# A change to a kernel

A Trainium2 kernel in raw Bass. Each change is traced through the code before it is run; then its result is given, and at the end why.

## The inputs

The reference program's inputs, by name, type and shape:

~~~text
x: float32 [8, 128, 256]
ctx_512: float32 [8, 128, 64]
L0_attn_in_proj_w: float32 [1024, 256]
L0_attn_conv_w: float32 [512, 4]
L0_attn_x_proj_w: float32 [160, 512]
L0_attn_dt_proj_w: float32 [512, 128]
L0_attn_dt_proj_b: float32 [512]
L0_attn_A_log: float32 [512, 16]
L0_attn_D: float32 [512]
L0_attn_out_proj_w: float32 [256, 512]
L0_xattn_Wq: float32 [2048, 256]
L0_xattn_w_kc_q: float32 [16, 128, 192]
L0_xattn_w_kc_kv: float32 [16, 128, 64]
L0_xattn_W_qr: float32 [16, 192, 64]
L0_xattn_W_kr: float32 [16, 64, 64]
L0_xattn_Wo: float32 [256, 2048]
L0_ffn_w_up: float32 [512, 256]
L0_ffn_w_down: float32 [256, 512]
~~~

## The kernel

This version passes the check below. Parts that the changes do not touch are left out, as marked.

~~~python
from contextlib import ExitStack
import numpy as np
import concourse.bass as bass
from concourse import mybir
F32 = mybir.dt.float32
BF16 = mybir.dt.bfloat16
ALU = mybir.AluOpType
ACT = mybir.ActivationFunctionType
AX = mybir.AxisListType
P = 128
T = 8
DM = 256
DI = 512
NST = 16
CONV = 4
RANK = 128
NH = 16
DQ = 192
HQ = DQ // 2
DC = 64
FF = 512
TOK = T * P
KM = DM // P
CI = DI // P
SA = 2
AG = NST // SA
# ... lines 27 to 33 stand in the diff
LN_EPS = 1e-5
Q_EPS = 1e-5
# ... lines 36 to 38 left out
LOG1P = ((-1.0091787944050354, 1.054368620450876), (0.085037870813565, 1.8093737199472424),
         (1.4305584042100898, 1.6479691307745081), (2.329466771417105, 0.6592544967069442))
def need(eng, sem, count):
    if isinstance(count, int) and count <= 0:
        return
# ... lines 44 to 50 stand in the diff
        def sem(name):
            return stack.enter_context(nc.semaphore(name))
        ps = stack.enter_context(nc.psum_tensor("ps", [P, 8, 512], F32))
        Mw = sb("Mw", [P, KM, 2, NH * HQ])
        Nw = sb("Nw", [P, G, 2, 4, P])
# ... lines 56 to 69 stand in the diff
        yT = sb("yT", [P, CI, P])
        x_t = sb("x_t", [P, DM])
        zs_t = sb("zs_t", [P, DI])
        ud_t = sb("ud_t", [P, DI])
        x1 = sb("x1", [P, DM])
# ... lines 75 to 81 stand in the diff
        fsum, wsc, rws = small[:, 0:2], small[:, 2:4], small[:, 4:6]
        neghalf = small[:, 6:7]
# ... lines 84 to 87 left out
        rsum = small[:, 36:40]
        qmax, qinv, deq = small[:, 40:41], small[:, 41:42], small[:, 43:44]
# ... lines 90 to 121 stand in the diff
        dA = reg_b[:, 8192:12288].rearrange("p (b n d) -> p b n d", b=RING, n=SA)
        delta_r = reg_c[:, 0:4096].rearrange("p (t d) -> p t d", t=T)
        du_r = reg_c[:, 4096:8192].rearrange("p (t d) -> p t d", t=T)
# ... lines 125 to 146 left out
        hT = carve(512).rearrange("p (k n) -> p k n", k=FF // P)
        x3 = carve(256)
# ... lines 149 to 168 stand in the diff
        st_x = sem("st_x"); st_z = sem("st_z"); st_u = sem("st_u")
        y2_s = sem("y2_s")
        op_s = sem("op_s"); ln1 = sem("ln1"); rs1 = sem("rs1"); x1_s = sem("x1_s")
        x1Tm = sem("x1Tm"); x1Te = sem("x1Te"); x1_out = sem("x1_out")
        ld_rope = sem("ld_rope"); ld_had = sem("ld_had")
# ... lines 174 to 180 left out
        t9m = sem("t9m"); t9e = sem("t9e"); t10m = sem("t10m"); q2c = sem("q2c"); q2_s = sem("q2_s")
        t11m = sem("t11m"); t11e = sem("t11e"); xr_s = sem("xr_s")
        t12m = sem("t12m"); ln3 = sem("ln3"); rs3 = sem("rs3")
        x3_s = sem("x3_s"); out_s = sem("out_s"); deq_s = sem("deq_s")
# ... lines 185 to 197 stand in the diff
        for kind, c in jobs:
            who = "act" if kind in by_act else "dve"
            tally[who] += 1
            freed[(kind, c)] = (who, tally[who])
        def pair(job):
# ... lines 203 to 212 stand in the diff
        @block.sync
# ... lines 214 to 259 stand in the diff
                need(sp, y2_s, t)
                sp.dma_start(zs_t[:, :], zs_dram[t]).then_inc(st_z, 16)
                need(sp, op_s, t)
                sp.dma_start(x_t[:, :].rearrange("p (k n) -> p k n", k=KM), x_tiles[t]).then_inc(st_x, 16)
# ... lines 264 to 274 stand in the diff
            sp.dma_start(had_s, had).then_inc(ld_had, 16)
            store_x1(T - 1)
# ... lines 277 to 292 left out
        def _(pe):
            def mm(o, l, r, start=True, stop=True):
                return pe.matmul(o, l, r, start=start, stop=stop)
            waited = set()
            def once(s, n):
                if (s.name, n) not in waited:
                    waited.add((s.name, n))
                    pe.wait_ge(s, n)
            for j, job in enumerate(jobs):
                kind, c = job
# ... lines 303 to 306 left out
                of = flat(job)
# ... lines 308 to 328 left out
                elif kind == "BCT":
                    pe.wait_ge(dve_free, freed[("BC", 0)][1])
                    once(ld["consts"], 16)
# ... lines 332 to 392 stand in the diff
                                 skip_group_check=True)
# ... lines 394 to 399 left out
            def state_sum(slot, count, last_state):
                pe.wait_ge(hc_s, count)
                for c in range(CI):
                    last = turn_onto(Y[:, c * P:(c + 1) * P], hc[:, slot, c * P:(c + 1) * P], False, last_state)
                last.then_inc(y_s, 1)
# ... lines 405 to 410 stand in the diff
                for k in range(KM):
                    last = turn_onto(ps[:, 6, k * P:(k + 1) * P], x_t[:, k * P:(k + 1) * P], False, True)
                last.then_inc(op_s, 1)
# ... lines 414 to 433 stand in the diff
                    pe.wait_ge(x1Te, t + 1)
                need(pe, ropem, k)
                for ab in range(2):
                    for c in range(QC):
                        col = (QC * g + c) * P
# ... lines 439 to 576 left out
        @block.scalar
# ... lines 578 to 589 stand in the diff
                take(("Z", p))
# ... lines 591 to 676 stand in the diff
                    if n >= BEHIND:
# ... lines 678 to 687 stand in the diff
            def take_q(k, g):
                act.wait_ge(qmm, k + 1)
                need(act, smm, k - 1)
                act.activation(qk[:, g % 2].rearrange("p i n -> p (i n)"), ps[:, 2, 0:256], ACT.Copy).then_inc(qev, 1)
            def soft(k, g):
                act.wait_ge(mx, k + 1)
                need(act, ptm, k - 1)
                for h in range(HG):
                    last = act.activation(prob[:, g % 2, h, :], scores_of[:, h % 2, h // 2, :], ACT.Exp,
                                          bias=negm[:, g % 2, h:h + 1], accum_out=sums[:, g % 2, h:h + 1])
# ... lines 698 to 758 left out
        def _(pool):
            for i, (a, _) in enumerate(LOG1P):
                pool.memset(shift[:, i:i + 1], -a)
            pool.memset(neghalf, -0.5).then_inc(cst, 1)
# ... lines 763 to 769 stand in the diff
            hd = DC // 2
            cos = rkv_s[:, 0:1, :].to_broadcast([P, T, DC])
            pool.tensor_tensor(kv_rows[:, :, :], ctx_s, cos, ALU.mult).then_inc(kvp, 1)
# ... lines 773 to 775 left out
            pool.tensor_tensor(v[:, :, hd:DC], ctx_s[:, :, 0:hd],
                               rkv_s[:, 1:2, hd:DC].to_broadcast([P, T, hd]), ALU.mult).then_inc(kvp, 1)
            pool.wait_ge(kvp, 3)
            pool.tensor_tensor(kv_rows[:, :, :], kv_rows[:, :, :], v, ALU.add).then_inc(kvp, 1)
# ... lines 780 to 802 stand in the diff
                                   Abc[:, g * SA:(g + 1) * SA, :], ALU.mult).then_inc(arg_s, 1)
# ... lines 804 to 812 stand in the diff
            with pool.Fori(2, T) as t:
# ... lines 814 to 821 left out
            def keep_x2(t):
                pool.wait_ge(x2_s, t + 1)
                need(pool, ln3, 4 * t - 3)
                pool.sem_inc(pool_passed, 1)
                pool.tensor_copy(x2, x2_new).then_inc(xr_s, 1)
            def step_kv(t):
                need(pool, cxm, G * t)
# ... lines 829 to 834 stand in the diff
            def slots(t, proj, merge, ff):
# ... lines 836 to 855 left out
        def _(dve):
            def take(job):
                dve.wait_ge(pe_job, pos[job] + 1)
# ... lines 859 to 876 left out
            dve.tensor_reduce(fsum[:, 1:2], wdn_raw, AX.X, ALU.add, apply_absolute_value=True).then_inc(ffs, 1)
            take(("FF", 0))
            dve.tensor_scalar(wsc, flat(("FF", 0))[:, 0:2], 1.0 / (FF * DM), Q_EPS, ALU.mult,
                              ALU.max).then_inc(dve_free, 1)
# ... lines 881 to 941 stand in the diff
                return bc[:, bass.ds(t, 1), n:n + 1].rearrange("p t n -> p (t n)")
            def state_decay(t, n):
                dve.wait_ge(da_s, NST * (t - 1) + n + 1)
# ... lines 945 to 978 left out
            def scan_step(t):
                state_decay(t, 0)
                for n in range(NST):
                    if n < NST - 1:
                        state_decay(t, n + 1)
                    state_add(t, n)
                    if n == 3:
                        gate(t - 1)
                    elif n == 9:
                        norm1_stats(t - 1)
                    elif n == 11:
                        norm1(t - 1)
# ... lines 991 to 1102 left out
    return (np.repeat(np.sin(f), 2, axis=-1).astype(np.float32),
            np.repeat(np.cos(f), 2, axis=-1).astype(np.float32))
# ... lines 1105 to 1112 left out
def _constants():
# ... lines 1114 to 1116 left out
    rope_q = np.stack([np.stack([pick(cos[:, :HQ]), pick(cos[:, HQ:])], 1),
# ... lines 1118 to 1120 left out
    return {
        "ident_c": np.eye(P, dtype=np.float32),
# ... lines 1123 to 1128 stand in the diff
    from concourse.bass_utils import run_bass_kernel_spmd
# ... lines 1130 to 1133 left out
    cols = lambda v: c(v.reshape(CI, P).T)
    arrays = {
        "x_fm": _tiles(x.reshape(TOK, DM).T),
        "x_tiles": c(x.transpose(0, 2, 1).reshape(T, KM, P, P).transpose(0, 2, 1, 3)),
        "wx": _tiles(w_in[:DI].T),
        "wz": _tiles(w_in[DI:].T),
# ... lines 1140 to 1146 stand in the diff
        "w_q": _tiles(a["L0_xattn_Wq"]),
        "w_kcq": c(a["L0_xattn_w_kc_q"].transpose(1, 0, 2)),
# ... lines 1149 to 1151 left out
        "w_o": _tiles(a["L0_xattn_Wo"].T),
        "ctx_kv": c(a["ctx_512"].transpose(1, 0, 2)),
        "w_up": c(_tiles(a["L0_ffn_w_up"].T).reshape(P, -1)),
        "w_dn": c(_tiles(a["L0_ffn_w_down"].T).reshape(P, -1)),
        **_constants(),
    }
    nc = bacc.Bacc("TRN2", target_bir_lowering=False, num_devices=1)
    args = [nc.dram_tensor(n, v.shape, F32, kind="ExternalInput").ap() for n, v in arrays.items()]
# ... lines 1160 to 1165 stand in the diff
~~~

## The check

Each version is built for the chip and then run in the instruction-level simulator with its race detector on. The run must end, and the outputs must be finite and agree with the reference within bounds. A version can fail by a data race, a semaphore race, a deadlock, NaN or inf, wrong values, a read of memory that it has not written, or a refusal by the build. The simulator fills memory that was never written with NaN and refuses most reads of bytes that still belong to an earlier tile.

## Change 1, to the kernel above

~~~diff
--- before.py
+++ after.py
@@ -27,7 +27,10 @@
 NA = 4
 RING = 4
 WRING = 4
+MRING = 2 * (DM + DQ)
 BEHIND = 3
+PE_SIDE = (0, 4, 8, 10)
+ACT_SIDE = (5, 9, 13, 15)
 G = 4
 HG = NH // G
 QC = HG * HQ // P
@@ -44,7 +47,7 @@
     eng.wait_ge(sem, count)
 def decoder_layer(nc, x_fm, x_tiles, wx, wz, conv_w, w_xp, w_dt, b_dt, a_log, d_skip, w_out,
                   w_q, w_kcq, w_qr, w_kr, w_kckv, w_o, ctx_kv, w_up, w_dn,
-                  ident_c, rope_q, rope_kv, had, out, zs_dram, ud_dram, x1_dram):
+                  ident_c, rope_q, rope_kv, had, zeros, out, zs_dram, ud_dram, x1_dram, a_dram):
     with ExitStack() as stack:
         def sb(name, shape, dt=F32):
             return stack.enter_context(nc.sbuf_tensor(name, shape, dt))
@@ -56,14 +59,13 @@
         Pw = sb("Pw", [P, NH // 2, DM])
         ident = sb("ident", [P, P])
         identb = sb("identb", [P, P], BF16)
-        ones = sb("ones", [P, P])
         wupq = sb("wupq", [P, KM, FF], BF16)
         wdnq = sb("wdnq", [P, FF // P, DM], BF16)
         kvT = sb("kvT", [P, T, P])
         kv_rows = sb("kv_rows", [P, T, DC])
         x1T = sb("x1T", [P, KM, TOK])
         w_out_s = sb("w_out_s", [P, CI, DM])
-        reg_a = sb("reg_a", [P, 9216])
+        reg_a = sb("reg_a", [P, 8192])
         reg_b = sb("reg_b", [P, 12288])
         reg_c = sb("reg_c", [P, 8192])
         hc = sb("hc", [P, WRING, DI])
@@ -75,7 +77,7 @@
         bc = sb("bc", [P, T, 2 * NST])
         cb_n = sb("cb_n", [P, NST])
         convw_s = sb("convw_s", [P, CI, CONV])
-        bdt_s = sb("bdt_s", [P, CI])
+        mring = sb("mring", [P, 2, MRING])
         dsk_s = sb("dsk_s", [P, CI])
         rkv_s = sb("rkv_s", [P, 2, DC])
         small = sb("small", [P, 64])
@@ -90,32 +92,34 @@
         qmax2, qinv2, deq2 = small[:, 44:45], small[:, 45:46], small[:, 47:48]
         stats2, aggr2 = small[:, 48:54], small[:, 54:56]
         cb0 = small[:, 62:63]
+        spare = small[:, 63:64]
         veps2, rstd2 = small[:, 56:57], small[:, 57:58]
         shift = small[:, 58:62]
-        wq_s = reg_a[:, 0:4096].rearrange("p (h m) -> p h m", h=NH)
-        kcq_s = reg_a[:, 4096:7168].rearrange("p (h q) -> p h q", h=NH)
-        wqr_s = reg_a[:, 0:3072]
-        wkr_s = reg_a[:, 3072:4096]
-        wo_s = reg_a[:, 4096:8192].rearrange("p (h m) -> p h m", h=NH)
-        kckv_s = reg_a[:, 8192:9216]
+        mw_flat = Mw[:, :, :, :].rearrange("p k a n -> p (k a n)")
+        nw_flat = Nw[:, :, :, :, :].rearrange("p g a c n -> p (g a c n)")
+        pw_flat = Pw[:, :, :].rearrange("p a m -> p (a m)")
+        wo_s = mw_flat[:, 0:4096].rearrange("p (h m) -> p h m", h=NH)
+        kckv_s = mw_flat[:, 4096:5120]
+        wqr_s = mw_flat[0:DC, 0:3072]
+        wkr_s = mw_flat[0:DC, 3072:4096]
+        kvdup = mw_flat[:, 5120:6144].rearrange("p (t n) -> p t n", t=T)
         U = reg_b[:, 0:4096].rearrange("p (c n) -> p c n", c=CI)
-        E = reg_b[:, 4096:8192].rearrange("p (c n) -> p c n", c=CI)
-        RX = reg_b[:, 8192:12288].rearrange("p (c n) -> p c n", c=CI)
-        xT = reg_c[:, 0:2048].rearrange("p (k n) -> p k n", k=KM)
-        wx_s = reg_c[:, 2048:3072].rearrange("p (k n) -> p k n", k=KM)
-        wz_s = reg_c[:, 3072:4096].rearrange("p (k n) -> p k n", k=KM)
-        dtr = reg_c[:, 4096:5120]
-        wxp_s = reg_c[:, 5120:5760].rearrange("p (c n) -> p c n", c=CI)
-        zs_st = reg_c[:, 6144:8192].rearrange("p (b n) -> p b n", b=2)
+        E = reg_b[:, 4096:6144].rearrange("p (s n) -> p s n", s=2)
+        ud_st = reg_b[:, 8192:10240].rearrange("p (s n) -> p s n", s=2)
+        squares = [reg_b[:, o:o + 1024] for o in (6144, 7168, 10240, 11264)]
+        xT = nw_flat[:, 0:2048].rearrange("p (k n) -> p k n", k=KM)
+        wx_s = nw_flat[:, 2048:3072].rearrange("p (k n) -> p k n", k=KM)
+        wz_s = nw_flat[:, 3072:4096].rearrange("p (k n) -> p k n", k=KM)
+        dtr = pw_flat[:, 0:1024]
+        wxp_s = pw_flat[:, 1024:1664].rearrange("p (c n) -> p c n", c=CI)
+        zs_st = x1T[:, :, :]
+        bdt_bc = mring[:, 0:1, 0:DI]
+        ones = x1[:, 0:P]
+        a_c = x1[:, P:P + NST * DI // P]
         wdt_s = zs_t[:, :]
         bcT = x_t[:, :]
         diag_d = ud_t[:, :].rearrange("p (c n) -> p c n", c=CI)
-        squares = [x1T[:, 0, :], x1T[:, 1, :]] + [
-            Pw[:, 4 * i:4 * i + 4, :].rearrange("p a m -> p (a m)") for i in range(2)]
-        ud_st = Nw[:, :, :, :, :].rearrange("p g a c n -> p (g a c n)").rearrange(
-            "p (c t n) -> p c t n", c=CI, t=T)
         wup_raw, wdn_raw = kvT[:, :, :].rearrange("p t n -> p (t n)"), hc[:, 2:4, :].rearrange("p s d -> p (s d)")
-        kvdup = hc[:, 0:2, :].rearrange("p s d -> p (s d)").rearrange("p (t n) -> p t n", t=T)
         ctx_s = yT[:, :, :].rearrange("p c n -> p (c n)").rearrange("p (t d) -> p t d", t=T)
         Abc = reg_a[:, 0:NST * DI].rearrange("p (n d) -> p n d", n=NST)
         H = reg_b[:, 0:NST * DI].rearrange("p (n d) -> p n d", n=NST)
@@ -149,20 +153,20 @@
         xh = carve(256)
         qb16 = carve(256).bitcast(BF16)
         qT16 = carve(256).bitcast(BF16).rearrange("p (k n) -> p k n", k=FF // P)
-        names = ("xT xT2 wx wz small1 xp a1 a2 a3 ffw ctx consts wout abc0 abc1 abc2 abc3").split()
+        names = ("xT xT2 wx wz convw dsk bdt alog xp wqr wo ffw ctx consts wout zero abc0 abc1 abc2 abc3 m0 m1").split()
         ld = {n: sem("ld_" + n) for n in names}
         pe_job = sem("pe_job")
         act_free = sem("act_free")
         dve_free = sem("dve_free")
         tap3 = sem("tap3"); conv_s = sem("conv_s"); silu_s = sem("silu_s")
-        abs_s = sem("abs_s"); exp_s = sem("exp_s")
+        abs_s = sem("abs_s"); exp_s = sem("exp_s"); ae_s = sem("ae_s"); a_out = sem("a_out")
         soft_s = sem("soft_s"); sqr_s = sem("sqr_s")
-        delta_s = sem("delta_s"); du_s = sem("du_s"); diagd_s = sem("diagd_s")
-        z_out = [sem(f"z_out{i}") for i in range(2)]; ud_out = sem("ud_out")
+        delta_s = sem("delta_s"); diagd_s = sem("diagd_s")
+        z_out = [sem(f"z_out{i}") for i in range(2)]; ud_out = [sem(f"ud_out{i}") for i in range(2)]
+        side_m = sem("side_m"); side_e = sem("side_e")
         kvp = sem("kvp"); kv_ready = sem("kv_ready")
-        nzero = sem("nzero"); wzero = sem("wzero"); cst = sem("cst")
+        cst = sem("cst")
         ffs = sem("ffs"); ffq = sem("ffq")
-        abc_s = sem("abc_s")
         dve_passed = sem("dve_passed"); pool_passed = sem("pool_passed"); act_passed = sem("act_passed")
         arg_s = sem("arg_s"); da_s = sem("da_s"); dah_s = sem("dah_s"); h_s = sem("h_s")
         cb_s = sem("cb_s"); hc_s = sem("hc_s"); y_s = sem("y_s"); udm = sem("udm")
@@ -185,13 +189,13 @@
         lev_s = sem("lev_s"); lev2_s = sem("lev2_s"); xh_s = sem("xh_s")
         def row(kind, *cs):
             return [(kind, c) for c in cs]
-        def turns(*cs):
-            return [(kind, c) for c in cs for kind in ("TDELTA", "TDU")]
-        jobs = row("X", *range(CI)) + row("Z", 0, 1) + row("FF", 0) + row("DTR", 0)
-        jobs += row("DT", *range(CI)) + row("BC", 0) + row("UD", *range(CI)) + row("BCT", 0) + row("M", 0, 1, 2, 3)
-        jobs += row("Z", 2, 3) + row("M", 4, 5, 6, 7)
-        jobs += row("KV", 0) + turns(0) + row("N", *range(QC)) + turns(1, 2, 3) + row("P", 0, 1)
-        by_act = ("Z", "DTR", "N", "P", "TDELTA", "TDU", "UD")
+        jobs = row("X", *range(CI)) + row("Z", 0) + row("DTR", 0) + row("FF", 0) + row("DT", 0, 1) + row("BC", 0)
+        jobs += row("DT", 2) + row("BCT", 0) + row("DT", 3) + row("UD", 0, 1, 2) + row("Z", 1, 2, 3) + row("UD", 3)
+        jobs += row("TU", *range(T // 2))
+        by_act = ("Z", "DTR", "UD")
+        side = row("P", *range(4)) + row("KV", 0, 1) + row("N", *range(2 * QC)) + row("M", *range(NH))
+        side_pos = {job: j for j, job in enumerate(side)}
+        per_step = len(side) // (T - 1)
         pos = {job: j for j, job in enumerate(jobs)}
         freed = {}
         tally = {"act": 0, "dve": 0}
@@ -203,10 +207,8 @@
             return ps[:, 2 * (pos[job] % 4):2 * (pos[job] % 4) + 2, :]
         def flat(job):
             return pair(job).rearrange("p a n -> p (a n)")
-        def query_products(p, i):
-            h = 2 * p + i
-            return (Mw[:, :, :, h * HQ:(h + 1) * HQ],
-                    pair(("M", p))[:, i, 0:2 * DQ].rearrange("p (k a j) -> p k a j", k=KM, a=2))
+        def side_bank(job):
+            return ps[:, 5 + 2 * (side_pos[job] % 2), :]
         scores_of = ps[:, 3:6:2, 0:256].rearrange("p e (i n) -> p e i n", i=2)
         context_of = ps[:, 7, 256:512]
         block = stack.enter_context(nc.Block())
@@ -214,46 +216,60 @@
         def _(sp):
             sp.dma_start(wx_s, wx).then_inc(ld["wx"], 16)
             sp.dma_start(xT[:, :, 0:512], x_fm[:, :, 0:512]).then_inc(ld["xT"], 16)
+            sp.dma_start(a_c, a_log.rearrange("n d -> (n d)").rearrange("(p j) -> p j", p=P)).then_inc(ld["alog"], 16)
             sp.dma_start(xT[:, :, 512:TOK], x_fm[:, :, 512:TOK]).then_inc(ld["xT2"], 16)
-            sp.dma_start(convw_s[:, :, :], conv_w).then_inc(ld["small1"], 16)
-            sp.dma_start(bdt_s[:, :], b_dt).then_inc(ld["small1"], 16)
-            sp.dma_start(dsk_s[:, :], d_skip).then_inc(ld["small1"], 16)
+            sp.dma_start(convw_s[:, :, :], conv_w).then_inc(ld["convw"], 16)
             sp.dma_start(wz_s, wz).then_inc(ld["wz"], 16)
             sp.dma_start(ident[:, :], ident_c).then_inc(ld["consts"], 16)
+            sp.dma_start(dsk_s[:, :], d_skip).then_inc(ld["dsk"], 16)
             sp.dma_start(wxp_s, w_xp).then_inc(ld["xp"], 16)
             sp.dma_start(wdt_s, w_dt).then_inc(ld["xp"], 16)
+            sp.dma_start(wup_raw, w_up).then_inc(ld["ffw"], 16)
+            sp.dma_start(wdn_raw, w_dn).then_inc(ld["ffw"], 16)
+            sp.wait_ge(ae_s, 1)
+            sp.dma_start(a_dram.rearrange("n d -> (n d)").rearrange("(p j) -> p j", p=P), a_c).then_inc(a_out, 16)
+            sp.dma_start(bdt_bc, b_dt.partition_broadcast(P)).then_inc(ld["bdt"], 16)
             sp.dma_start(ctx_s, ctx_kv).then_inc(ld["ctx"], 16)
             sp.dma_start(rkv_s[:, :, :], rope_kv).then_inc(ld["ctx"], 16)
-            sp.dma_start(wup_raw, w_up).then_inc(ld["ffw"], 16)
-            sp.dma_start(wdn_raw, w_dn).then_inc(ld["ffw"], 16)
-            sp.dma_start(wq_s, w_q).then_inc(ld["a1"], 16)
-            sp.dma_start(kcq_s, w_kcq).then_inc(ld["a1"], 16)
+            sp.wait_ge(a_out, 16)
+            for g in range(NST // NA):
+                sp.dma_start(Abc[:, g * NA:(g + 1) * NA, :],
+                             a_dram[g * NA:(g + 1) * NA].rearrange("n d -> (n d)").partition_broadcast(P)
+                             ).then_inc(ld[f"abc{g}"], 16)
             sp.dma_start(w_out_s[:, :, :], w_out).then_inc(ld["wout"], 16)
+            sp.dma_start(wo_s, w_o).then_inc(ld["wo"], 16)
+            sp.dma_start(kckv_s, w_kckv).then_inc(ld["wo"], 16)
             def store_gates(p):
                 sp.wait_ge(act_free, freed[("Z", p)][1])
                 sp.dma_start(zs_dram[:, :, p * P:(p + 1) * P].rearrange("t d b -> d t b"),
                              zs_st[:, p % 2, :].rearrange("p (t b) -> p t b", t=T)).then_inc(z_out[p % 2], 16)
+            def store_skip(p):
+                sp.wait_ge(act_free, freed[("UD", p)][1])
+                sp.dma_start(ud_dram[2 * p:2 * p + 2].rearrange("t b d -> b t d"),
+                             ud_st[:, p % 2, :].rearrange("p (t d) -> p t d", t=2)).then_inc(ud_out[p % 2], 16)
+            def load_m(m):
+                s = m % 2
+                if m == 0:
+                    sp.wait_ge(dve_free, freed[("DT", T // 2 - 1)][1])
+                if m >= 2:
+                    sp.wait_ge(side_m, side_pos[("M", 2 * m - 3)] + 1)
+                sp.dma_start(mring[:, s, 0:2 * DM], w_q[:, 2 * m:2 * m + 2, :]).then_inc(ld[f"m{s}"], 16)
+                sp.dma_start(mring[:, s, 2 * DM:MRING], w_kcq[:, 2 * m:2 * m + 2, :]).then_inc(ld[f"m{s}"], 16)
             store_gates(0)
-            store_gates(1)
-            for c in range(CI):
-                sp.wait_ge(act_free, freed[("UD", c)][1])
-                sp.dma_start(ud_dram[:, :, c * P:(c + 1) * P].rearrange("t b d -> b t d"),
-                             ud_st[:, c]).then_inc(ud_out, 16)
-            store_gates(2)
-            store_gates(3)
-            sp.wait_ge(pe_job, pos[("M", NH // 2 - 1)] + 1)
-            sp.dma_start(wqr_s[0:DC], w_qr).then_inc(ld["a2"], 16)
-            sp.dma_start(wkr_s[0:DC], w_kr).then_inc(ld["a2"], 16)
-            sp.dma_start(wo_s, w_o).then_inc(ld["a3"], 16)
-            sp.dma_start(kckv_s, w_kckv).then_inc(ld["a3"], 16)
-            for g in range(NST // NA):
-                sp.wait_ge(pe_job, pos[("N", QC - 1) if g < 2 else ("P", 1)] + 1)
-                sp.dma_start(Abc[:, g * NA:(g + 1) * NA, :],
-                             a_log[g * NA:(g + 1) * NA].rearrange("n d -> (n d)").partition_broadcast(P)
-                             ).then_inc(ld[f"abc{g}"], 16)
+            store_skip(0)
+            store_skip(1)
+            store_skip(2)
+            for p in range(1, CI):
+                store_gates(p)
+            store_skip(3)
+            sp.wait_ge(pe_job, pos[("Z", CI - 1)] + 1)
+            sp.dma_start(nw_flat, zeros).then_inc(ld["zero"], 16)
+            load_m(0)
+            load_m(1)
             for o in z_out:
                 sp.wait_ge(o, 16 * (CI // 2))
-            sp.wait_ge(ud_out, 16 * CI)
+            for o in ud_out:
+                sp.wait_ge(o, 16 * (T // 4))
             def stage(t):
                 need(sp, udm, t)
                 sp.dma_start(ud_t[:, :], ud_dram[t]).then_inc(st_u, 16)
@@ -264,11 +280,21 @@
             def store_x1(t):
                 sp.wait_ge(x1_s, t + 1)
                 sp.dma_start(x1_dram[t], x1[:, :]).then_inc(x1_out, 16)
-            sp.wait_ge(pe_job, pos[("BCT", 0)] + 1)
+            sp.wait_ge(pe_job, pos[("UD", T // 2 - 1)] + 1)
             stage(0)
-            with sp.Fori(1, T) as t:
+            for t in range(1, T):
                 stage(t)
+                for m in range(2, NH // 2):
+                    if side_pos[("M", 2 * m - 3)] // per_step == t - 1 and side_pos[("M", 2 * m - 3)] % per_step < 2:
+                        load_m(m)
                 store_x1(t - 1)
+                if t == 1:
+                    sp.wait_ge(side_m, side_pos[("P", 3)] + 1)
+                    sp.dma_start(wqr_s, w_qr).then_inc(ld["wqr"], 16)
+                    sp.dma_start(wkr_s, w_kr).then_inc(ld["wqr"], 16)
+                for m in range(2, NH // 2):
+                    if side_pos[("M", 2 * m - 3)] // per_step == t - 1 and side_pos[("M", 2 * m - 3)] % per_step >= 2:
+                        load_m(m)
             sp.wait_ge(arg_s, AG * (T - 1))
             sp.wait_ge(da_s, NST * (T - 1))
             sp.dma_start(reg_a[:, 0:1536], rope_q).then_inc(ld_rope, 16)
@@ -332,61 +358,67 @@
                     for i in range(2):
                         last = pe.transpose(of[:, i * P:(i + 1) * P], bcT[:, i * P:(i + 1) * P], ident[:, :])
                 elif kind == "DTR":
-                    pe.wait_ge(silu_s, CI)
                     once(ld["xp"], 32)
-                    for half in range(2):
-                        for k in range(CI):
+                    for k in range(CI):
+                        pe.wait_ge(silu_s, k + 1)
+                        for half in range(2):
                             last = mm(o[:, half, :], wxp_s[:, k, 0:RANK],
                                       U[:, k, half * 512:(half + 1) * 512], k == 0, k == CI - 1)
                 elif kind == "DT":
                     once(act_free, freed[("DTR", 0)][1])
-                    for half in range(2):
-                        last = mm(o[:, half, :], wdt_s[:, c * P:(c + 1) * P],
-                                  dtr[:, half * 512:(half + 1) * 512])
-                elif kind == "M":
-                    once(ld["a1"], 32)
                     for i in range(2):
-                        h = 2 * c + i
-                        for k in range(KM):
-                            last = mm(o[:, i, k * DQ:(k + 1) * DQ], wq_s[:, h, k * P:(k + 1) * P],
-                                      kcq_s[:, h, :])
+                        t = 2 * c + i
+                        last = mm(o[:, i, :], dtr[:, t * P:(t + 1) * P], wdt_s)
                 elif kind == "FF":
                     pe.wait_ge(ffs, 2)
                     pe.wait_ge(cst, 2)
                     last = mm(of[:, 0:2], ones[:, :], fsum)
                 elif kind == "UD":
                     once(diagd_s, CI)
-                    for t in range(T):
-                        last = mm(of[:, t * P:(t + 1) * P], U[:, c, t * P:(t + 1) * P], diag_d[:, c, :])
-                elif kind in ("TDELTA", "TDU"):
+                    for i in range(2):
+                        t = 2 * c + i
+                        for k in range(CI):
+                            last = mm(o[:, i, k * P:(k + 1) * P], U[:, k, t * P:(t + 1) * P], diag_d[:, k, :])
+                elif kind == "TU":
                     once(ld["consts"], 16)
-                    s, src = {"TDELTA": (delta_s, RX), "TDU": (du_s, E)}[kind]
-                    pe.wait_ge(s, c + 1)
-                    for t in range(T):
-                        last = pe.transpose(of[:, t * P:(t + 1) * P], src[:, c, t * P:(t + 1) * P],
-                                            ident[:, :])
+                    for i in range(2):
+                        t = 2 * c + i
+                        for k in range(CI):
+                            last = pe.transpose(o[:, i, k * P:(k + 1) * P], U[:, k, t * P:(t + 1) * P], ident[:, :])
+                last.then_inc(pe_job, 1)
+            pe.wait_ge(dve_free, freed[("TU", T // 2 - 1)][1])
+            def side_job(j):
+                job = side[j]
+                kind, c = job
+                o = side_bank(job)
+                need(pe, side_e, j - 1)
+                if kind == "KV":
+                    once(kv_ready, 2)
+                    for i in range(T // 2):
+                        last = pe.transpose(o[:, i * P:(i + 1) * P], kvdup[:, c * (T // 2) + i, :], ident[:, :])
+                elif kind == "P":
+                    once(ld["wo"], 32)
+                    for i in range(2):
+                        for e in range(2):
+                            h = 2 * (2 * c + i) + e
+                            last = mm(o[e * DC:(e + 1) * DC, i * DM:(i + 1) * DM],
+                                      kckv_s[:, h * DC:(h + 1) * DC], wo_s[:, h, :])
                 elif kind == "N":
-                    once(ld["a2"], 32)
-                    once(wzero, 1)
-                    for g in range(G):
+                    once(ld["wqr"], 32)
+                    for i in range(2):
                         for ab in range(2):
-                            i = 2 * g + ab
-                            col = ab * NH * HQ + (QC * g + c) * P
-                            last = mm(of[:, i * P:(i + 1) * P], wqr_s[:, col:col + P],
-                                      wkr_s[:, (HG * g + c) * DC:(HG * g + c + 2) * DC])
-                elif kind == "P":
-                    once(ld["a3"], 32)
-                    for i in range(4):
-                        for e in range(2):
-                            h = 2 * (4 * c + i) + e
-                            last = mm(of[e * DC:(e + 1) * DC, i * DM:(i + 1) * DM],
-                                      kckv_s[:, h * DC:(h + 1) * DC], wo_s[:, h, :])
-                elif kind == "KV":
-                    pe.wait_ge(kv_ready, 2)
-                    for t in range(T):
-                        last = pe.transpose(of[:, t * P:(t + 1) * P], kvdup[:, t, :], ident[:, :])
-                last.then_inc(pe_job, 1)
-            pe.wait_ge(act_free, freed[("TDU", CI - 1)][1])
+                            g = 2 * (c % 2) + i
+                            col = ab * NH * HQ + (QC * g + c // 2) * P
+                            last = mm(o[:, (2 * i + ab) * P:(2 * i + ab + 1) * P], wqr_s[:, col:col + P],
+                                      wkr_s[:, (HG * g + c // 2) * DC:(HG * g + c // 2 + 2) * DC])
+                elif kind == "M":
+                    m = c // 2
+                    once(ld[f"m{m % 2}"], 32 * (m // 2 + 1))
+                    w = mring[:, m % 2, :]
+                    for k in range(KM):
+                        last = mm(o[:, k * DQ:(k + 1) * DQ], w[:, c % 2 * DM + k * P:c % 2 * DM + (k + 1) * P],
+                                  w[:, 2 * DM + c % 2 * DQ:2 * DM + (c % 2 + 1) * DQ])
+                last.then_inc(side_m, 1)
             Y = ps[:, 4, :]
             def turn_onto(o, src, start, stop):
                 return pe.matmul(o, src, ident[:, :], start=start, stop=stop, is_transpose=True,
@@ -405,6 +437,7 @@
             def out_proj(t):
                 pe.wait_ge(y2_s, t + 1)
                 need(pe, x1_s, t)
+                need(pe, x1Te, t)
                 for c in range(CI):
                     mm(ps[:, 6, 0:DM], yT[:, c, :], w_out_s[:, c, :], c == 0, c == CI - 1)
                 pe.wait_ge(st_x, 16 * (t + 1))
@@ -414,20 +447,22 @@
             def turn_x1(t):
                 pe.wait_ge(x1_s, t + 1)
                 for k in range(KM):
-                    last = pe.transpose(ps[:, 7, k * P:(k + 1) * P], x1[:, k * P:(k + 1) * P], ident[:, :])
+                    last = pe.transpose(ps[:, 6, DM + k * P:DM + (k + 1) * P], x1[:, k * P:(k + 1) * P], ident[:, :])
                 last.then_inc(x1Tm, 1)
             skip_sum(0)
             state_sum(0, 1, True)
-            pe.wait_ge(act_free, freed[("P", 1)][1])
             pe.wait_ge(ld["wout"], 16)
-            with pe.Fori(1, T) as t:
+            for t in range(1, T):
                 skip_sum(t)
                 for n in range(NST):
                     state_sum((n + 1) % WRING, NST * (t - 1) + n + 2, n == NST - 1)
+                    if n in PE_SIDE:
+                        side_job(per_step * (t - 1) + PE_SIDE.index(n))
                     if n == 3:
                         out_proj(t - 1)
                     elif n == 11:
                         turn_x1(t - 1)
+            pe.wait_ge(side_e, len(side))
             def project(t, g):
                 k = G * t + g
                 if g == 0:
@@ -578,12 +613,16 @@
         def _(act):
             def take(job):
                 act.wait_ge(pe_job, pos[job] + 1)
-            act.wait_ge(ld["small1"], 48)
-            for c in range(CI):
+            act.wait_ge(ld["alog"], 16)
+            act.activation(a_c, a_c, ACT.Exp).then_inc(ae_s, 1)
+            act.wait_ge(cst, 1)
+            act.activation(spare, neghalf, ACT.Silu).then_inc(act_passed, 1)
+            act.wait_ge(ld["convw"], 16)
+            def last_tap(c):
                 take(("X", c))
                 act.activation(U[:, c, :], flat(("X", c)), ACT.Copy,
                                scale=convw_s[:, c, CONV - 1:CONV]).then_inc(tap3, 1)
-            for c in range(CI):
+            def gated(c):
                 act.wait_ge(dve_free, freed[("X", c)][1])
                 act.activation(U[:, c, :], U[:, c, :], ACT.Silu).then_inc(silu_s, 1)
             def gates(p):
@@ -591,86 +630,97 @@
                 if p >= 2:
                     act.wait_ge(z_out[p % 2], 16)
                 act.activation(zs_st[:, p % 2, :], flat(("Z", p)), ACT.Silu).then_inc(act_free, 1)
+            last_tap(0)
+            last_tap(1)
+            gated(0)
+            last_tap(2)
+            gated(1)
+            last_tap(3)
+            gated(2)
             gates(0)
-            gates(1)
+            gated(3)
             take(("DTR", 0))
             act.activation(dtr, flat(("DTR", 0)), ACT.Copy).then_inc(act_free, 1)
-            for c in range(CI):
-                take(("DT", c))
-                act.activation(E[:, c, :], flat(("DT", c)), ACT.Abs, bias=bdt_s[:, c:c + 1]).then_inc(abs_s, 1)
-            def squares_of(c):
-                act.wait_ge(abs_s, c + 1)
-                act.activation(E[:, c, :], E[:, c, :], ACT.Exp, scale=-1.0).then_inc(exp_s, 1)
-                act.wait_ge(exp_s, c + 1)
+            def step_pair(buf, p):
+                return buf[:, 2 * p:2 * p + 2, :].rearrange("p t d -> p (t d)")
+            def squares_of(p):
+                e = E[:, p % 2, :]
+                act.wait_ge(dve_free, freed[("DT", p)][1])
+                need(act, delta_s, p - 1)
+                act.activation(e, step_pair(delta_r, p), ACT.Abs).then_inc(abs_s, 1)
+                act.wait_ge(abs_s, p + 1)
+                act.activation(e, e, ACT.Exp, scale=-1.0).then_inc(exp_s, 1)
+                act.wait_ge(exp_s, p + 1)
                 for i in range(len(LOG1P)):
-                    if c >= 1:
-                        act.wait_ge(soft_s, 5 * (c - 1) + (5 if i == 0 else i + 1))
-                    act.activation(squares[i], E[:, c, :], ACT.Square, bias=shift[:, i:i + 1]).then_inc(sqr_s, 1)
-            def turned(kind, c):
-                dst = {"TDELTA": delta_r, "TDU": du_r}.get(kind)
-                dst = ud_st[:, c] if kind == "UD" else dst[:, :, c * P:(c + 1) * P]
-                take((kind, c))
-                act.activation(dst, flat((kind, c)).rearrange("p (t n) -> p t n", t=T),
-                               ACT.Copy).then_inc(act_free, 1)
-            def exp_of_a(i):
-                act.wait_ge(ld[f"abc{i}"], 16)
-                v = Abc[:, i * NA:(i + 1) * NA, :]
-                act.activation(v, v, ACT.Exp).then_inc(abc_s, 1)
+                    if p >= 1:
+                        act.wait_ge(soft_s, 5 * (p - 1) + (5 if i == 0 else i + 1))
+                    act.activation(squares[i], e, ACT.Square, bias=shift[:, i:i + 1]).then_inc(sqr_s, 1)
+            def skips(p):
+                take(("UD", p))
+                if p >= 2:
+                    act.wait_ge(ud_out[p % 2], 16)
+                act.activation(ud_st[:, p % 2, :], flat(("UD", p)), ACT.Copy).then_inc(act_free, 1)
             def decay(t, n):
                 act.wait_ge(arg_s, AG * (t - 1) + n // SA + 1)
                 need(act, h_s, NST * (t - 1) + n + 1 - RING)
+                if t == 1 and n in (0, 2):
+                    act.wait_ge(dve_free, freed[("TU", n // 2)][1])
                 act.activation(ps[:, n % RING, :], dA[:, n // SA % RING, n % SA, :], ACT.Exp,
                                scale=-1.0).then_inc(da_s, 1)
             def weigh(t, n):
                 act.wait_ge(h_s, NST * (t - 1) + n + 1)
                 need(act, y_s, NST * (t - 1) + n + 2 - WRING)
-                act.sem_inc(act_passed, 1)
                 s = NST + n
                 act.activation(hc[:, (n + 1) % WRING, :], H[:, n, :], ACT.Copy,
-                               scale=bc[:, bass.ds(t, 1), s:s + 1].rearrange("p t n -> p (t n)")
-                               ).then_inc(hc_s, 1)
-            act.wait_ge(cst, 1)
+                               scale=bc[:, t, s:s + 1]).then_inc(hc_s, 1)
             squares_of(0)
-            for c in range(CI):
-                turned("UD", c)
+            skips(0)
             squares_of(1)
+            skips(1)
+            skips(2)
+            squares_of(2)
+            gates(1)
             gates(2)
             gates(3)
-            squares_of(2)
-            for o in z_out:
-                act.wait_ge(o, 16 * (CI // 2))
-            turned("TDELTA", 0)
-            turned("TDU", 0)
-            act.wait_ge(nzero, 1)
+            skips(3)
+            squares_of(3)
+            act.wait_ge(cb_s, 2)
+            act.wait_ge(dve_free, freed[("TU", 0)][1])
+            act.activation(hc[:, 0, :], du_r[:, 0, :], ACT.Copy, scale=cb0).then_inc(hc_s, 1)
+            def take_x1(t):
+                act.wait_ge(x1Tm, t + 1)
+                act.activation(x1T[:, :, bass.ts(t, P)],
+                               ps[:, 6, DM:2 * DM].rearrange("p (k n) -> p k n", k=KM), ACT.Copy).then_inc(x1Te, 1)
             nv = Nw[:, :, :, :, :].rearrange("p g a c n -> p (g a) c n")
             lo, hi = slice(0, DC), slice(DC, P)
             pieces = {0: [((0, 96), 0, lo, lo), ((96, 128), 0, hi, hi)],
                       1: [((0, 64), 1, hi, lo), ((64, 128), 2, lo, hi)],
                       2: [((0, 32), 3, lo, lo), ((32, 64), 3, hi, hi), ((64, 128), 3, hi, hi)]}
-            for c in range(QC):
-                if c == 1:
-                    squares_of(3)
-                take(("N", c))
-                src = flat(("N", c)).rearrange("p (x n) -> p x n", n=P)
-                for (p0, p1), tile, dst, frm in pieces[c]:
-                    last = act.activation(nv[p0:p1, :, tile, dst], src[p0:p1, :, frm], ACT.Copy)
-                last.then_inc(act_free, 1)
-            for c in range(1, CI):
-                turned("TDELTA", c)
-                turned("TDU", c)
-            act.wait_ge(cb_s, 2)
-            act.wait_ge(act_free, freed[("TDU", CI - 1)][1])
-            act.activation(hc[:, 0, :], du_r[:, 0, :], ACT.Copy, scale=cb0).then_inc(hc_s, 1)
-            for q in range(2):
-                take(("P", q))
-                act.activation(Pw[:, 4 * q:4 * q + 4, :].rearrange("p a m -> p (a m)"),
-                               flat(("P", q)), ACT.Copy).then_inc(act_free, 1)
-            def take_x1(t):
-                act.wait_ge(x1Tm, t + 1)
-                act.activation(x1T[:, :, bass.ts(t, P)],
-                               ps[:, 7, 0:DM].rearrange("p (k n) -> p k n", k=KM), ACT.Copy).then_inc(x1Te, 1)
-            for i in range(NST // NA):
-                exp_of_a(i)
+            def take_side(j):
+                job = side[j]
+                kind, c = job
+                o = side_bank(job)
+                act.wait_ge(side_m, j + 1)
+                if kind == "KV":
+                    if c == 0:
+                        act.wait_ge(ffq, 2)
+                    last = act.activation(kvT[:, c * (T // 2):(c + 1) * (T // 2), :].rearrange("p t n -> p (t n)"), o,
+                                          ACT.Copy)
+                elif kind == "P":
+                    last = act.activation(pw_flat[:, c * 2 * DM:(c + 1) * 2 * DM], o, ACT.Copy)
+                elif kind == "N":
+                    if c == 0:
+                        act.wait_ge(ld["zero"], 16)
+                    src = o.rearrange("p (x n) -> p x n", n=P)
+                    for (p0, p1), tile, dst, frm in pieces[c // 2]:
+                        last = act.activation(nv[p0:p1, 4 * (c % 2):4 * (c % 2) + 4, tile, dst], src[p0:p1, :, frm],
+                                              ACT.Copy)
+                elif kind == "M":
+                    if c == 0:
+                        act.wait_ge(side_m, side_pos[("N", 2 * QC - 1)] + 1)
+                    last = act.activation(Mw[:, :, :, c * HQ:(c + 1) * HQ],
+                                          o[:, 0:2 * DQ].rearrange("p (k a j) -> p k a j", k=KM, a=2), ACT.Copy)
+                last.then_inc(side_e, 1)
             def scan_step(t, carried):
                 for n in range(NST):
                     decay(t, n)
@@ -678,10 +728,11 @@
                         weigh(t, n - BEHIND)
                     elif carried:
                         weigh(t - 1, NST + n - BEHIND)
+                    if n in ACT_SIDE:
+                        take_side(per_step * (t - 1) + ACT_SIDE.index(n))
                 take_x1(t - 1)
-            scan_step(1, False)
-            with act.Fori(2, T) as t:
-                scan_step(t, True)
+            for t in range(1, T):
+                scan_step(t, t > 1)
             for n in range(BEHIND):
                 weigh(T - 1, NST + n - BEHIND)
             take_x1(T - 1)
@@ -763,7 +814,7 @@
             pool.memset(ones[:, :], 1.0).then_inc(cst, 1)
             pool.wait_ge(ld["consts"], 16)
             pool.tensor_copy(identb[:, :], ident[:, :]).then_inc(cst, 1)
-            pool.wait_ge(ld["small1"], 48)
+            pool.wait_ge(ld["dsk"], 16)
             for c in range(CI):
                 pool.tensor_scalar(diag_d[:, c, :], ident[:, :], dsk_s[:, c:c + 1], None, ALU.mult).then_inc(diagd_s, 1)
             pool.wait_ge(ld["ctx"], 32)
@@ -780,23 +831,9 @@
             pool.wait_ge(kvp, 4)
             for e in range(2):
                 pool.tensor_copy(kvdup[:, :, e * DC:(e + 1) * DC], kv_rows[:, :, :]).then_inc(kv_ready, 1)
-            def delta_u(c):
-                pool.wait_ge(soft_s, 5 * c + 5)
-                pool.wait_ge(dve_free, freed[("DT", c)][1])
-                pool.tensor_tensor(RX[:, c, :], RX[:, c, :], E[:, c, :], ALU.add).then_inc(delta_s, 1)
-                pool.wait_ge(delta_s, c + 1)
-                pool.tensor_tensor(E[:, c, :], RX[:, c, :], U[:, c, :], ALU.mult).then_inc(du_s, 1)
-            delta_u(0)
-            pool.wait_ge(ud_out, 16 * CI)
-            pool.memset(Nw[:, :, :, :, :], 0.0).then_inc(nzero, 1)
-            pool.wait_ge(pe_job, pos[("M", NH // 2 - 1)] + 1)
-            pool.wait_ge(nzero, 1)
-            pool.memset(reg_a[DC:P, 0:4096], 0.0).then_inc(wzero, 1)
-            pool.wait_ge(wzero, 1)
-            delta_u(1)
-            delta_u(2)
             def arg(t, g):
-                pool.wait_ge(abc_s, g * SA // NA + 1)
+                if isinstance(t, int) and t == 1:
+                    pool.wait_ge(ld[f"abc{g * SA // NA}"], 16)
                 need(pool, da_s, NST * (t - 1) + SA * (g + 1 - RING))
                 pool.sem_inc(pool_passed, 1)
                 pool.tensor_tensor(dA[:, g % RING], delta_r[:, bass.ds(t, 1), :].to_broadcast([P, SA, DI]),
@@ -804,9 +841,14 @@
             def rstd_of(v, r, s, n, o):
                 pool.wait_ge(s, n)
                 pool.tensor_tensor(r, v, neghalf, ALU.pow).then_inc(o, 1)
-            pool.wait_ge(act_free, freed[("TDELTA", CI - 1)][1])
+            pool.wait_ge(delta_s, 1)
+            for o in ud_out:
+                pool.wait_ge(o, 16 * (T // 4))
             def scan_step(t):
                 for g in range(AG):
+                    if isinstance(t, int) and t == 1 and g == 2:
+                        pool.wait_ge(soft_s, 5 * (T // 2))
+                        pool.wait_ge(delta_s, T // 2)
                     arg(t, g)
                 rstd_of(veps, rstd, ln1, 3 * t, rs1)
             scan_step(1)
@@ -829,6 +871,8 @@
                 pool.sem_inc(pool_passed, 1)
                 pool.tensor_copy(kv_step, kv_rows[:, bass.ds(t, 1), :].rearrange("p t d -> p (t d)")).then_inc(kvs_s, 1)
             def step_kT(t):
+                if isinstance(t, int) and t == 0:
+                    pool.wait_ge(side_e, side_pos[("KV", 1)] + 1)
                 need(pool, smm, G * t)
                 pool.sem_inc(pool_passed, 1)
                 pool.tensor_copy(kvT_step, kvT[:, bass.ds(t, 1), :].rearrange("p t n -> p (t n)")).then_inc(kts_s, 1)
@@ -881,61 +925,64 @@
             dve.wait_ge(dve_free, freed[("FF", 0)][1])
             dve.reciprocal(rws, wsc).then_inc(ffs, 1)
             dve.wait_ge(ffs, 3)
-            n = 3
-            for i, (raw, dst) in enumerate(((wup_raw, wupq[:, :, :]), (wdn_raw, wdnq[:, :, :]))):
+            def ternary(i, raw, dst):
+                n = 3 + 2 * i
                 dve.tensor_scalar(raw, raw, rws[:, i:i + 1], -1.0, ALU.mult, ALU.max).then_inc(ffs, 1)
                 dve.wait_ge(ffs, n + 1)
                 dve.tensor_scalar(raw, raw, 1.0, ROUND, ALU.min, ALU.add).then_inc(ffs, 1)
                 dve.wait_ge(ffs, n + 2)
                 dve.tensor_scalar(dst.rearrange("p k n -> p (k n)"), raw, -ROUND, None, ALU.add).then_inc(ffq, 1)
-                n += 2
-            def take_query_products(p):
-                take(("M", p))
-                for i in range(2):
-                    last = dve.tensor_copy(*query_products(p, i))
-                last.then_inc(dve_free, 1)
-            def softplus(c):
+            def biased(p):
+                take(("DT", p))
+                dve.tensor_tensor(delta_r[:, 2 * p:2 * p + 2, :], pair(("DT", p)),
+                                  bdt_bc.to_broadcast([P, 2, DI]), ALU.add).then_inc(dve_free, 1)
+            def step_pair(buf, p):
+                return buf[:, 2 * p:2 * p + 2, :].rearrange("p t d -> p (t d)")
+            def softplus(p):
                 acc = squares[0]
+                e = E[:, p % 2, :]
                 for i, (_, b) in enumerate(LOG1P):
-                    dve.wait_ge(sqr_s, len(LOG1P) * c + i + 1)
+                    dve.wait_ge(sqr_s, len(LOG1P) * p + i + 1)
                     if i == 0:
                         dve.tensor_scalar(acc, acc, b * b, LOG1P_LEAD, ALU.add, ALU.mult).then_inc(soft_s, 1)
                     else:
                         dve.scalar_tensor_tensor(acc, squares[i], b * b, acc, ALU.add, ALU.mult).then_inc(soft_s, 1)
-                    dve.wait_ge(soft_s, 5 * c + i + 1)
-                dve.tensor_tensor(E[:, c, :], E[:, c, :], acc, ALU.mult).then_inc(soft_s, 1)
-            for c in range(CI):
-                dve.wait_ge(abs_s, c + 1)
-                dve.tensor_scalar(RX[:, c, :], flat(("DT", c)), bdt_s[:, c:c + 1], 0.0, ALU.add,
-                                  ALU.max).then_inc(dve_free, 1)
+                    dve.wait_ge(soft_s, 5 * p + i + 1)
+                dve.tensor_tensor(e, e, acc, ALU.mult).then_inc(soft_s, 1)
+                dve.wait_ge(soft_s, 5 * p + 5)
+                delta = step_pair(delta_r, p)
+                dve.scalar_tensor_tensor(delta, delta, 0.0, e, ALU.max, ALU.add).then_inc(delta_s, 1)
+            def step_inputs(p):
+                take(("TU", p))
+                dve.wait_ge(delta_s, p + 1)
+                dve.tensor_tensor(step_pair(du_r, p), flat(("TU", p)), step_pair(delta_r, p), ALU.mult
+                                  ).then_inc(dve_free, 1)
+            dve.wait_ge(ld["bdt"], 16)
+            biased(0)
+            biased(1)
             take(("BC", 0))
             dve.tensor_copy(bcT, flat(("BC", 0))[:, 0:2 * P]).then_inc(dve_free, 1)
-            softplus(0)
+            ternary(0, wup_raw, wupq[:, :, :])
+            biased(2)
             take(("BCT", 0))
             dve.tensor_copy(bc[:, :, :].rearrange("p (j i) n -> p i j n", i=2),
                             flat(("BCT", 0))[:, 0:2 * P].rearrange("p (i j n) -> p i j n", i=2, n=2 * NST)
                             ).then_inc(dve_free, 1)
+            biased(3)
+            softplus(0)
             dve.wait_ge(dve_free, freed[("BCT", 0)][1])
             dve.tensor_tensor(cb_n[:, :], bc[:, 0, 0:NST], bc[:, 0, NST:2 * NST], ALU.mult).then_inc(cb_s, 1)
-            for p in range(4):
-                take_query_products(p)
+            ternary(1, wdn_raw, wdnq[:, :, :])
             dve.wait_ge(cb_s, 1)
             dve.tensor_reduce(cb0, cb_n[:, :], AX.X, ALU.add).then_inc(cb_s, 1)
             softplus(1)
-            for p in range(4, NH // 2):
-                take_query_products(p)
-            take(("KV", 0))
-            dve.wait_ge(ffq, 2)
-            dve.tensor_copy(kvT[:, :, :].rearrange("p t n -> p (t n)"), flat(("KV", 0))).then_inc(dve_free, 1)
+            step_inputs(0)
             softplus(2)
+            step_inputs(1)
             softplus(3)
-            dve.wait_ge(soft_s, 5 * CI)
-            dve.wait_ge(delta_s, CI - 1)
-            dve.tensor_tensor(RX[:, CI - 1, :], RX[:, CI - 1, :], E[:, CI - 1, :], ALU.add).then_inc(delta_s, 1)
-            dve.wait_ge(delta_s, CI)
-            dve.wait_ge(du_s, CI - 1)
-            dve.tensor_tensor(E[:, CI - 1, :], RX[:, CI - 1, :], U[:, CI - 1, :], ALU.mult).then_inc(du_s, 1)
-            dve.wait_ge(act_free, freed[("TDU", CI - 1)][1])
+            step_inputs(2)
+            step_inputs(3)
+            dve.wait_ge(dve_free, freed[("TU", T // 2 - 1)][1])
             def step_du(t):
                 return du_r[:, bass.ds(t, 1), :].rearrange("p t d -> p (t d)")
             def step_b(t, n):
@@ -1123,6 +1170,7 @@
         "rope_q": np.ascontiguousarray(rope_q.reshape(P, -1).astype(np.float32)),
         "rope_kv": np.ascontiguousarray(np.stack([ck, sk], 1).astype(np.float32)),
         "had": _hadamard(P),
+        "zeros": np.zeros((P, G * 2 * 4 * P), np.float32),
     }
 def kernel(**inputs):
     import concourse.bacc as bacc
@@ -1140,7 +1188,7 @@
         "conv_w": _tiles(a["L0_attn_conv_w"]),
         "w_xp": _tiles(a["L0_attn_x_proj_w"].T),
         "w_dt": c(a["L0_attn_dt_proj_w"].T),
-        "b_dt": cols(a["L0_attn_dt_proj_b"]),
+        "b_dt": c(a["L0_attn_dt_proj_b"]),
         "a_log": c(a["L0_attn_A_log"].T),
         "d_skip": cols(a["L0_attn_D"]),
         "w_out": _tiles(a["L0_attn_out_proj_w"].T),
@@ -1160,6 +1208,7 @@
     args.append(nc.dram_tensor("out", (T, P, DM), F32, kind="ExternalOutput").ap())
     args += [nc.dram_tensor(n, (T, P, w), F32, kind="Internal").ap()
              for n, w in (("zs_dram", DI), ("ud_dram", DI), ("x1_dram", DM))]
+    args.append(nc.dram_tensor("a_dram", (NST, DI), F32, kind="Internal").ap())
     decoder_layer(nc, *args)
     r = run_bass_kernel_spmd(nc, [arrays], core_ids=[0])
     return r.results[0]["out"]
~~~

### Trace

1. Hunks in order.
 - Constants: `MRING`=2*(256+192)=896, `PE_SIDE`, `ACT_SIDE`.
 - Buffers: `ones`, `bdt_s` dropped, `reg_a` 9216 to 8192, `mring` added. Aliases move: `xT`/`wx_s`/`wz_s` to `Nw`, `dtr`/`wxp_s` to `Pw`, `zs_st` to `x1T`, `ones`/`a_c` to `x1`, `wo_s`/`kckv_s`/`wqr_s`/`wkr_s`/`kvdup` to `Mw`, `ud_st`/`squares` to `reg_b`, where `E` shrinks.
 - Semaphores: `small1` split; `side_m`, `side_e`, `ae_s`, `a_out`, `ud_out[2]` added; `abc_s`, `nzero`, `wzero`, `du_s` dropped.
 - Jobs: new order; M, N, P, KV become `side` in banks 5 and 7.
 - SP: new loads, `load_m`, unrolled loop. PE: DT token-major, TU, `side_job`, `turn_x1` in bank 6. ACT: exp of A first, `take_side`, unrolled. Pool: `delta_u` and memsets gone. DVE: `biased`, new `softplus`, `step_inputs`. Host: `zeros`, flat `b_dt`, `a_dram`.

2. Space in floats per partition. Mw 6144, Nw 4096, Pw 2048, ident 128, identb 64, wupq 512, wdnq 512, kvT 1024, kv_rows 512, x1T 2048, w_out_s 1024, reg_a 8192, reg_b 12288, reg_c 8192, hc 2048, yT 512, x_t 256, zs_t 512, ud_t 512, x1 256, bc 256, cb_n 16, convw 16, mring 1792, dsk 4, rkv 128, small 64. The sum is 53156, or 212624 bytes. The Trainium skill, "SBUF", gives 224 KiB less 16 KiB, which is about 208 KiB. It fits by about 200 bytes; rounding `dsk_s` up to 32 bytes costs only 16.

3. Do the free counts match program order? The act jobs are Z0, DTR, UD0, UD1, UD2, Z1, Z2, Z3, UD3. ACT runs gates(0), dtr, skips 0, 1, 2, gates 1, 2, 3, skips(3): equal. The DVE jobs are X0-3, FF, DT0, DT1, BC, DT2, BCT, DT3, TU0-3, and the printed DVE code follows that order.

4. Can the prologue lock? Positions: Z0 4, DTR 5, FF 6, DT0 7, DT1 8, BC 9, DT2 10, BCT 11, DT3 12, UD0-2 13-15, Z1-3 16-18, UD3 19, TU0-3 20-23. TU0 reuses the banks of Z1, which ACT frees in gates(1), after `squares_of(2)`. That needs soft_s 10 and delta_s 1, both from softplus(0) and softplus(1), which DVE runs before `step_inputs(0)`. softplus(3) needs `squares_of(3)`, which needs skips(3) and soft_s 15, and softplus(2) precedes it. `skips(2)` waits for `ud_out[0]` at 16 and SP stores skip 0 earlier; gates(3) waits for `z_out[1]` at 16, from store_gates(1), which SP reaches after skip 2. No cycle.

5. Softplus buffers. `E` slot p%2 is rewritten after delta_s p-1, so p-2 is finished. `squares[0]` waits for 5(p-1)+5, and square i for 5(p-1)+i+1, the count of its reader. Four polynomial operations and one product make 5. The last operation computes max(x,0)+e, and ACT's Abs read x before that through `sqr_s`. The values are right.

6. `DT`: `dtr` slice [128 rank,128 tok] against `wdt_s` [128,512] gives token rows, 512 columns, one bank. `biased` has one PSUM operand and one SBUF operand. The bias in `mring[:, 0]` is loaded before `ld["bdt"]`, and `load_m(0)` waits for DT3 freed. The 2-D source into a 3-D destination has the same form as the Abc broadcast load did.

7. DTR interleaves halves with k outer. The halves are separate banks, so the start flag of one does not clear bits of the other ("PSUM" of the Trainium skill: the zero region is one bank).

8. `reg_b` reuse. `dA` slots 0 and 1 (8192:10240) cover `ud_st`: Pool waits for both `ud_out` at 32 = 16*(T//4), two stores each. Slots 2 and 3 cover squares 2 and 3: at g == 2 Pool waits for soft_s 20 and delta_s 4. Step 1 reads `delta_r[1]`, in pair 0, covered by delta_s 1. H covers U, E and squares 0 and 1; DVE first waits for TU3, behind every PE read of U and its own softplus.

9. Decay banks 0-3 at t=1: TU0 held 0 and 1, TU1 held 2 and 3; the waits at n=0 and n=2 name exactly those. Banks 4-7 held TU2 and TU3, and PE waits for TU3 freed before `skip_sum(0)`.

10. x1T holds `zs_st`, and the ACT wait on `z_out` for stores 2 and 3 was removed. Could take_x1(0) overwrite bytes still being stored? SP waits for both `z_out` at 32 before stage(0); the gate, out_proj(0), x1_s, x1Tm and take_x1 all depend on that stage. Ordered. The same chain covers `a_c` in x1 (a_out 16) and `ones`, whose FF matmul is behind DVE's own wait.

11. yT held `ctx_s`, and KV now runs in step 2. gate(0) in step 1 needs da_s, hence arg_s, and Pool issues arg only after its wait for kvp 4, past every ctx read. The address of `v` is in lines left out.

12. Side jobs: 4+2+6+16=28, per_step 4. Job j waits for side_e j-1, which frees job j-2's bank. Widths are 512, 512, 512 and 384.
 Timing in step t: ACT n=5 needs PE n=0, which needs weigh(t,0) (ACT n=3) and gate(t-1); the gate needs DVE to pass decay 4, issued by ACT at n=4. ACT n=9 needs PE n=4, weigh 4 at ACT n=7. n=13 needs PE n=8, weigh 8 at 11. n=15 needs PE n=10, weigh 10 at 13. It moves for first, middle and last t.

13. Weights in Mw: P jobs 0-3 read `wo_s`; SP waits for side_m 4 before loading wqr over it. kvdup at 5120:6144 is apart. N jobs 6-11 wait for 32, and their K=64 operands both start at partition 0. g=2*(c%2)+i matches `nv` rows 4*(c%2)+2i+ab. ACT writes Mw only from job 12, after side_m 12. Nw is zeroed after PE finishes Z3, and ACT waits for `zero`. Pw is rewritten after DTR, DT and BC.

14. `load_m`: M1 is job 13, so m=2 loads at t=4; M3 is 15, m=3 at t=4; m=4 and 5 at t=5; m=6 and 7 at t=6. M4 is job 16, PE step 5. Waits of 32*(m//2+1) count both transfers in full, and no later load of a slot starts before its readers end. Slices 512+192*(c%2) end at 896.

15. Bank 6 now has out_proj in 0:256 and turn_x1 in 256:512. turn_x1 waits for x1_s, after DVE's use; the next out_proj waits for x1Te t. That take is at the end of the ACT step before, so no lock. PE's later uses of bank 6 are left out, yet ACT runs take_x1(T-1) before its phase-two evacuations.

16. A: `a_c` has 64 columns; exp, store, wait a_out, broadcast back; decay uses scale -1. kvT: ACT waits for ffq 2, and Pool waits for side_e of KV 1. ffs counts for `ternary` are 4, 5, 6, 7. `spare` reads neghalf after cst 1.

17. Weighing: no fault on the printed lines. The riskiest access is take_x1(0) over the gate staging in x1T, closed by SP's `z_out` waits before `stage(0)`. Residual risk lies in unseen lines and the margin of about 200 bytes. The forecast is a pass.

Verdict before the run: it passes the check (chance of passing: 85 in 100).

### Result

The version passed the check. It also gave the right result on a Trainium2 chip.

## Why change 1 passed

A near version failed with a data race:

~~~text
PsumBankConflict: PSUM bank conflict (core 0): Activation WRITE(ps) and the earlier PE WRITE(ps) both use PSUM bank 2, partitions 0-31, and nothing orders them: the earlier instruction is PE instruction #111 and engine Activation is only synchronized with PE instructions through #107.
Prior Instruction I-367 :  PE Matmult out=[dt.float32@ps_set+1408:[[4096, 128], [1, 128]]] in=[dt.float32@ident_set:[[128, 128], [1, 128]], dt.float32@reg_b_set+3328:[[12288, 128], [1, 128]]] start_tensor_calc=True stop_tensor_calc=True is_transpose=True tile_size=(128, 128) tile_position=(0, 0) 
[cut]
~~~

From that version to this one:

~~~diff
--- before.py
+++ after.py
@@ -194,5 +194,5 @@
         jobs += row("TU", *range(T // 2))
         by_act = ("Z", "DTR", "UD")
-        side = row("KV", 0, 1) + row("P", *range(4)) + row("N", *range(2 * QC)) + row("M", *range(NH))
+        side = row("P", *range(4)) + row("KV", 0, 1) + row("N", *range(2 * QC)) + row("M", *range(NH))
         side_pos = {job: j for j, job in enumerate(side)}
         per_step = len(side) // (T - 1)
@@ -664,4 +664,6 @@
                 act.wait_ge(arg_s, AG * (t - 1) + n // SA + 1)
                 need(act, h_s, NST * (t - 1) + n + 1 - RING)
+                if t == 1 and n in (0, 2):
+                    act.wait_ge(dve_free, freed[("TU", n // 2)][1])
                 act.activation(ps[:, n % RING, :], dA[:, n // SA % RING, n % SA, :], ACT.Exp,
                                scale=-1.0).then_inc(da_s, 1)
@@ -871,5 +873,5 @@
             def step_kT(t):
                 if isinstance(t, int) and t == 0:
-                    pool.wait_ge(side_e, 2)
+                    pool.wait_ge(side_e, side_pos[("KV", 1)] + 1)
                 need(pool, smm, G * t)
                 pool.sem_inc(pool_passed, 1)
~~~

The easiest place to break is the hand-over of PSUM banks 0 to 3 from the prologue to the first decays. `TU` job 1 is position 21, so `2 * (pos[job] % 4)` puts it in banks 2 and 3. `decay(1, 2)` writes bank 2 (`n % RING`).

The near version's message names offset `ps_set+1408`, which is bank 2, column 384. Its input `reg_b_set+3328` is `U` chunk 3, token tile 2. That is the fourth transpose of `("TU", 1)`, PE #111. ACT was ordered only through #107, four instructions earlier and so just before this job: it had waited for `freed[("TU", 0)]` before filling `hc`, and for nothing later. The message does not print the ACT instruction; the decay at n = 2 is the likely one.

The added `act.wait_ge(dve_free, freed[("TU", n // 2)][1])` at n = 2 closes it. DVE raises that count after reading both banks, and it took the job through `pe_job`, so PE's writes precede it. At n = 0 the line repeats an earlier wait.

The rule comes from the message and the page "PSUM": two engines must be kept ordered on one bank and 32-partition quadrant. That page says the chip does not arbitrate.

The trace in hindsight. The forecast was right. Step 9 decided it: it put `TU` 0 in banks 0 and 1, `TU` 1 in banks 2 and 3, and named the waits at n = 0 and n = 2. Recounted, the 212624 bytes, job positions, side positions and `load_m` trips all hold. Step 17 ranked the `x1T` staging as riskiest, while the near version broke at the banks of step 9. Steps 11, 12, 13 and 15 leaned partly on left-out lines: the address of `v`, the body of `skip_sum`, the `BC` matmul and later uses of bank 6. The pass settles these in the simulator, and it shows that the tensors fit; the chip run gave right values.

To carry over. When prologue jobs are reordered or moved to another engine, map each last job to its PSUM banks. Then check that the first main-loop writer of each bank waits for that job's release or a later one by the same engine, not only for an earlier job's.
